# Layer norm, decayed recurrence mixer and int8 gated projection with residual

A Trainium2 kernel in raw Bass, and a series of changes to it. Each change is traced through the code, then its result is given.

The kernel walks 128 tiles of 128 tokens in numbered slots. Five engine programs run the same slots at different look-aheads: SP loads and stores rows, DVE does statistics, scans and combinations, ACT does normalising, scaling, copies and sigmoids, PE does transposes and products, and Pool does carries, reciprocal roots and the final gating. Slots -13 to -1 fill the pipeline, and in them, and in the `prepare(u)` that precedes each, the engines also turn, scale and split the mixer's weights into fp16 upper and lower halves. Weight preparation borrows the PSUM banks and the `gate` buffer that later slots use for other values. Every order between engines comes from counting semaphores that only grow, so each wait names the number of increments that must have landed.

## The reference

~~~python
import numpy as np
import jax
import jax.numpy as jnp
def _softmax(x, axis=-1):
    return jax.nn.softmax(x, axis=axis)
def _gelu(x):
    return jax.nn.gelu(x, approximate=True)
def _silu(x):
    return jax.nn.silu(x)
def _sigmoid(x):
    return jax.nn.sigmoid(x)
def _layernorm(x, axis=-1, eps=1e-05):
    m = jnp.mean(x, axis=axis, keepdims=True)
    v = jnp.var(x, axis=axis, keepdims=True)
    return (x - m) / jnp.sqrt(v + eps)
def _scatter_add(tgt, idx, src, axis=0):
    return tgt.at[idx].add(src)
def _segment_sum(src, seg, n):
    return jax.ops.segment_sum(src, seg, n)
kernel_name = 'mk_recurrent_d1_jaxref_r2_8f5a67'
def setup_inputs(seed: int=0):
    np.random.seed(seed)
    _w = jnp.asarray
    def _L0_attn_setup():
        import jax, jax.numpy as jnp
        import numpy as np
        from jax import lax
        B, S, H = (8, 2048, 512)
        key = jax.random.key(seed)
        ks = jax.random.split(key, 9)
        x = jax.random.normal(ks[0], (B, S, H), dtype=jnp.float32)
        time_decay = jax.random.normal(ks[1], (H,), dtype=jnp.float32) * 0.01
        time_mix_k = jnp.ones((H,), dtype=jnp.float32) * 0.5
        time_mix_v = jnp.ones((H,), dtype=jnp.float32) * 0.5
        time_mix_r = jnp.ones((H,), dtype=jnp.float32) * 0.5
        sc = 1.0 / np.sqrt(H)
        Wk = jax.random.uniform(ks[2], (H, H), jnp.float32, -sc, sc)
        Wv = jax.random.uniform(ks[3], (H, H), jnp.float32, -sc, sc)
        Wr = jax.random.uniform(ks[4], (H, H), jnp.float32, -sc, sc)
        Wo = jax.random.uniform(ks[5], (H, H), jnp.float32, -sc, sc)
        return {'x': x, 'time_decay': time_decay, 'time_mix_k': time_mix_k, 'time_mix_v': time_mix_v, 'time_mix_r': time_mix_r, 'Wk': Wk, 'Wv': Wv, 'Wr': Wr, 'Wo': Wo}
    _L0_attn_in = _L0_attn_setup()
    def _L0_ffn_setup():
        import jax, jax.numpy as jnp
        import numpy as np
        INT8_MAX = 127.0
        def _absmax_scale(x, axes):
            amax = jnp.max(jnp.abs(x), axis=axes, keepdims=True)
            return jnp.maximum(amax, 1e-12) / INT8_MAX
        key = jax.random.key(seed)
        k1, k2 = jax.random.split(key)
        lhs = jax.random.normal(k1, (4, 4096, 512), dtype=jnp.float32)
        rhs = jax.random.normal(k2, (512, 512), dtype=jnp.float32)
        return {'lhs': lhs, 'rhs': rhs}
    _L0_ffn_in = _L0_ffn_setup()
    _d = {'L0_attn_x': _L0_attn_in['x'], 'L0_attn_time_decay': _L0_attn_in['time_decay'], 'L0_attn_time_mix_k': _L0_attn_in['time_mix_k'], 'L0_attn_time_mix_v': _L0_attn_in['time_mix_v'], 'L0_attn_time_mix_r': _L0_attn_in['time_mix_r'], 'L0_attn_Wk': _L0_attn_in['Wk'], 'L0_attn_Wv': _L0_attn_in['Wv'], 'L0_attn_Wr': _L0_attn_in['Wr'], 'L0_attn_Wo': _L0_attn_in['Wo'], 'L0_ffn_rhs': _L0_ffn_in['rhs']}
    _x0 = _d['L0_attn_x']
    _d['L0_attn_x'] = jax.random.normal(jax.random.fold_in(jax.random.key(seed), 1), (8, 2048, 512), dtype=_x0.dtype)
    del _x0
    return _d
def reference(L0_attn_x, L0_attn_time_decay, L0_attn_time_mix_k, L0_attn_time_mix_v, L0_attn_time_mix_r, L0_attn_Wk, L0_attn_Wv, L0_attn_Wr, L0_attn_Wo, L0_ffn_rhs):
    def _L0_attn_ref(x, time_decay, time_mix_k, time_mix_v, time_mix_r, Wk, Wv, Wr, Wo):
        import jax, jax.numpy as jnp
        import numpy as np
        from jax import lax
        B, S, H = (8, 2048, 512)
        d = jnp.exp(-jnp.exp(time_decay))
        b, s, h = x.shape
        def step(state, xt):
            new_state = xt + state * d
            return (new_state, state)
        init = jnp.zeros((b, h), dtype=x.dtype)
        _, prev = lax.scan(step, init, jnp.swapaxes(x, 0, 1))
        prev = jnp.swapaxes(prev, 0, 1)
        k_in = x * time_mix_k + prev * (1.0 - time_mix_k)
        v_in = x * time_mix_v + prev * (1.0 - time_mix_v)
        r_in = x * time_mix_r + prev * (1.0 - time_mix_r)
        _k = jnp.einsum('bsh,oh->bso', k_in, Wk)
        v = jnp.einsum('bsh,oh->bso', v_in, Wv)
        r = jax.nn.sigmoid(jnp.einsum('bsh,oh->bso', r_in, Wr))
        out = r * jnp.einsum('bsh,oh->bso', v, Wo)
        return out
    def _L0_ffn_ref(lhs, rhs):
        import jax, jax.numpy as jnp
        import numpy as np
        INT8_MAX = 127.0
        def _absmax_scale(x, axes):
            amax = jnp.max(jnp.abs(x), axis=axes, keepdims=True)
            return jnp.maximum(amax, 1e-12) / INT8_MAX
        lhs_scale = _absmax_scale(lhs, (2,))
        rhs_scale = _absmax_scale(rhs, (0,))
        q_lhs = jnp.clip(jnp.round(lhs / lhs_scale), -INT8_MAX, INT8_MAX).astype(jnp.int8)
        q_rhs = jnp.clip(jnp.round(rhs / rhs_scale), -INT8_MAX, INT8_MAX).astype(jnp.int8)
        acc = jax.lax.dot_general(q_lhs, q_rhs, (((2,), (0,)), ((), ())), preferred_element_type=jnp.int32)
        return acc.astype(jnp.float32) * lhs_scale * rhs_scale
    x = L0_attn_x
    xn = _layernorm(x, axis=-1)
    s = _L0_attn_ref(xn, L0_attn_time_decay, L0_attn_time_mix_k, L0_attn_time_mix_v, L0_attn_time_mix_r, L0_attn_Wk, L0_attn_Wv, L0_attn_Wr, L0_attn_Wo)
    g = _silu(_L0_ffn_ref(xn, L0_ffn_rhs))
    x = x + s * g
    return x
_drawn_inputs = setup_inputs
def setup_inputs(seed=0):
    import zlib
    import numpy as np
    out = dict(_drawn_inputs(seed))
    spreads = {'L0_attn_time_mix_k': (0.5, 0.2),
     'L0_attn_time_mix_v': (0.5, 0.2),
     'L0_attn_time_mix_r': (0.5, 0.2)}
    factors = {'L0_attn_time_decay': 8.0}
    for name, (base, spread) in spreads.items():
        noise = np.random.default_rng([zlib.crc32(name.encode()), seed]).standard_normal(out[name].shape)
        drawn = base * np.exp(spread * noise) if base else spread * noise
        out[name] = jnp.asarray(drawn.astype(out[name].dtype))
    for name, factor in factors.items():
        out[name] = (out[name] * factor).astype(out[name].dtype)
    return out
~~~

## The kernel

This version passes the check below.

~~~python
from contextlib import ExitStack
import concourse.bass as bass
from concourse import mybir
F32 = mybir.dt.float32
I32 = mybir.dt.int32
I16 = mybir.dt.int16
F16 = mybir.dt.float16
BF16 = mybir.dt.bfloat16
ALU = mybir.AluOpType
ACT = mybir.ActivationFunctionType
AX_X = mybir.AxisListType.X
P = 128
GT = 4
RING = 16
MAGIC = 12582912.0
LOW_BASE = 16384.0
INT8_MAX = 127.0
EXPONENT = 0x7F800000
EPS = 1e-5
def mixer_kernel(nc, x, time_decay, mix_k, mix_v, mix_r, Wk, Wv, Wr, Wo, rhs, out):
    B, S, H = x.shape
    HC = H // P
    TB = S // P
    NT = B * TB
    SEQ = TB
    GTOK = GT * P
    assert HC == GT and TB == RING and H == 512 and GTOK == 512
    GS = TB // GT
    x_rows = x.rearrange("b s h -> (b s) h")
    out_rows = out.rearrange("b s h -> (b s) h")
    with ExitStack() as ctx:
        def sb(name, shape, dt=F32):
            return ctx.enter_context(nc.sbuf_tensor(name, shape, dt))
        def psum(name):
            return ctx.enter_context(nc.psum_tensor(name, [P, 512], F32))
        def sem(name):
            return ctx.enter_context(nc.semaphore(name))
        x_sb = sb("x_sb", [P, RING, H])
        xn = sb("xn", [P, 2 * GT, H])
        y = sb("y", [P, 2, H])
        bn = sb("bn", [P, 2, 6])
        mv = sb("mv", [P, 2, GT, 2])
        vpe = sb("vpe", [P, 2, GT])
        rstd = sb("rstd", [P, 2, GT])
        mrs = sb("mrs", [P, 2, GT])
        nmr = sb("nmr", [P, 2, GT])
        amax = sb("amax", [P, 2, GT])
        lscale = sb("lscale", [P, GS, GT])
        linv = sb("linv", [P, GS, GT])
        tv = sb("tv", [P, 2, GTOK])
        tr = sb("tr", [P, 2, GTOK])
        state = sb("state", [P, 2 * HC, GTOK + 1])
        v32 = sb("v32", [P, 2, GTOK])
        r32 = sb("r32", [P, 2, GTOK])
        v_hi = sb("v_hi", [P, 2, HC, GTOK], F16)
        v_lo = sb("v_lo", [P, 2, HC, GTOK], F16)
        r_hi = sb("r_hi", [P, 2, HC, GTOK], F16)
        r_lo = sb("r_lo", [P, 2, HC, GTOK], F16)
        qT = sb("qT", [P, 2 * GT, HC * P], BF16)
        gate = sb("gate", [P, 8, H])
        f1 = gate[:, 0:2, :]
        sf = gate[:, 2:4, :]
        sr = gate[:, 4:6, :]
        p2 = gate[:, 6:8, :]
        wvo_hi = sb("wvo_hi", [P, HC, H], F16)
        wvo_lo = sb("wvo_lo", [P, HC, H], F16)
        wr_hi = sb("wr_hi", [P, HC, H], F16)
        wr_lo = sb("wr_lo", [P, HC, H], F16)
        wq = sb("wq", [P, HC, H], BF16)
        rscale = sb("rscale", [P, H])
        ident = sb("ident", [P, P])
        neg_base = sb("neg_base", [P, 1])
        ident16 = sb("ident16", [P, P], BF16)
        magic = sb("magic", [P, 1])
        neg_half = sb("neg_half", [P, GT])
        minus_one = sb("minus_one", [P, GT])
        eps = sb("eps", [P, GT])
        zero = sb("zero", [P, 1])
        td = sb("td", [P, HC])
        decay = sb("decay", [P, HC])
        mix = sb("mix", [P, 2, HC])
        omix = sb("omix", [P, 2, HC])
        mabs = sb("mabs", [P, 2, HC])
        oabs = sb("oabs", [P, 2, HC])
        csum = sb("csum", [P, 2, HC])
        cinv = sb("cinv", [P, 2, HC])
        cpow = sb("cpow", [P, 2, HC])
        amix = sb("amix", [P, 2, HC])
        bmix = sb("bmix", [P, 2, HC])
        wmax = sb("wmax", [P, 5])
        wall = sb("wall", [P, 5])
        wbound = sb("wbound", [P, 2])
        wpow = sb("wpow", [P, 2])
        wrec = sb("wrec", [P, 2])
        wscale = sb("wscale", [P, 2])
        wback = sb("wback", [P, 2])
        wrow = sb("wrow", [P, 2, HC])
        wo_in, wr_in = gate[:, 0:HC, :], gate[:, HC:2 * HC, :]
        wv_in = sb("wv_in", [P, HC, H])
        rhs_in = sb("rhs_in", [P, HC, H])
        woT = sb("woT", [P, HC, H])
        colmax = sb("colmax", [P, H])
        colscale = sb("colscale", [P, HC])
        colinv = sb("colinv", [P, HC])
        R_ps, VO_ps, F_ps, Y_ps = psum("R_ps"), psum("VO_ps"), psum("F_ps"), psum("Y_ps")
        YT_ps = Y_ps[:, :].bitcast(BF16)[:, 0:H]
        XT_ps = [psum("XT0"), psum("XT1")]
        W_ps = [psum("W0"), psum("W1")]
        wr_banks = [Y_ps, W_ps[1], R_ps, VO_ps]
        wo_banks = [F_ps, W_ps[0], Y_ps, W_ps[1]]
        wvo_banks = [W_ps[0], W_ps[1], VO_ps, F_ps]
        x_loaded = [sem(f"x_loaded{r}") for r in range(RING)]
        out_stored = [sem(f"out_stored{r}") for r in range(RING)]
        wo_loaded, wv_loaded, wr_loaded, rhs_loaded = (sem(n) for n in ("wo_loaded", "wv_loaded", "wr_loaded", "rhs_loaded"))
        mix_loaded, td_loaded = sem("mix_loaded"), sem("td_loaded")
        ident_zero, ident_ready = sem("ident_zero"), sem("ident_ready")
        wo_turned, wr_turned, wvo_done = sem("wo_turned"), sem("wr_turned"), sem("wvo_done")
        woT_ready, prep_step = sem("woT_ready"), sem("prep_step")
        decay_half, decay_ready = sem("decay_half"), sem("decay_ready")
        consts_ready, mix_ready = sem("consts_ready"), sem("mix_ready")
        colmax_ready, colmax_turned, colscale_ready = sem("colmax_ready"), sem("colmax_turned"), sem("colscale_ready")
        scales_spread, rscale_ready, rhs_scaled = sem("scales_spread"), sem("rscale_ready"), sem("rhs_scaled")
        wr_max, wvo_max, wr_max_all, wvo_max_all = (sem(n) for n in ("wr_max", "wvo_max", "wr_max_all", "wvo_max_all"))
        wr_scale_ready, wvo_scale_ready, wr_hi_ready, wvo_hi_ready = (
            sem(n) for n in ("wr_scale_ready", "wvo_scale_ready", "wr_hi_ready", "wvo_hi_ready"))
        wr_ready, wvo_ready, wq_ready = sem("wr_ready"), sem("wvo_ready"), sem("wq_ready")
        bn_part, stats_done = sem("bn_part"), sem("stats_done")
        rstd_step, rstd_done = sem("rstd_step"), sem("rstd_done")
        xn_done, amax_done, lscale_done, linv_done = sem("xn_done"), sem("amax_done"), sem("lscale_done"), sem("linv_done")
        y_done, yT_done, q_done = sem("y_done"), sem("yT_done"), sem("q_done")
        xT_done, tmix_done, carry_done, scan_done = sem("xT_done"), sem("tmix_done"), sem("carry_done"), sem("scan_done")
        v32_done, r32_done = sem("v32_done"), sem("r32_done")
        v_hi_done, r_hi_done, v_lo_done, r_lo_done = sem("v_hi_done"), sem("r_hi_done"), sem("v_lo_done"), sem("r_lo_done")
        R_done, VO_done, F_done = sem("R_done"), sem("VO_done"), sem("F_done")
        sr_done, f1_done, sf_done, p2_done = sem("sr_done"), sem("f1_done"), sem("sf_done"), sem("p2_done")
        silu_done, prod_done, out_done = sem("silu_done"), sem("prod_done"), sem("out_done")
        block = ctx.enter_context(nc.Block())
        LEAD = 13
        WVO_HALVES = ((-3, 0), (-2, 1), (-1, 2), (-1, 3))
        def each_slot(eng, slot, prepare=lambda u: None):
            for u in range(-LEAD, 1):
                prepare(u)
                slot(u, u)
            with eng.Fori(0, B - 1) as b:
                for r in range(1, SEQ + 1):
                    slot(b * SEQ + r, r)
            for u in range((B - 1) * SEQ + 1, NT):
                slot(u, u)
        def live(u, ahead):
            return not isinstance(u, int) or 0 <= u + ahead < NT
        def filling(u):
            return isinstance(u, int) and u < -1
        def groups(u, r, ahead):
            return (u + ahead) // GT if isinstance(u, int) else (u - r) // GT + (r + ahead) // GT
        def wait(eng, semaphore, value):
            if not isinstance(value, int) or value > 0:
                eng.wait_ge(semaphore, value)
        @block.sync
        def _(sp):
            def prepare(u):
                if u == -11:
                    with nc.allow_non_contiguous_dma(reason="512 values, once"):
                        sp.dma_start(mix[:, 0, :], mix_v.rearrange("(c p) -> p c", p=P)).then_inc(mix_loaded, 16)
                        sp.dma_start(mix[:, 1, :], mix_r.rearrange("(c p) -> p c", p=P)).then_inc(mix_loaded, 16)
                        sp.dma_start(td[:, :], time_decay.rearrange("(c p) -> p c", p=P)).then_inc(td_loaded, 16)
                for at, tile, weight, loaded in ((-11, wr_in, Wr, wr_loaded), (-9, wo_in, Wo, wo_loaded),
                                                 (-7, wv_in, Wv, wv_loaded), (-6, rhs_in, rhs, rhs_loaded)):
                    if u == at:
                        sp.dma_start(tile[:, :, :], weight.rearrange("(c p) n -> p c n", p=P)).then_inc(loaded, 16)
            def slot(u, r):
                if live(u, 15):
                    ring = (r + 15) % RING
                    turns = (u + 15) // RING if isinstance(u, int) else (u - r) // RING + (r + 15) // RING
                    wait(sp, out_stored[ring], turns * 16)
                    sp.dma_start(x_sb[:, ring, :], x_rows[bass.ds((u + 15) * P, P), :]).then_inc(x_loaded[ring], 16)
                if live(u, 0):
                    wait(sp, out_done, u + 1)
                    sp.dma_start(out_rows[bass.ds(u * P, P), :], x_sb[:, r % RING, :]).then_inc(out_stored[r % RING], 16)
            slot(-LEAD - 2, -LEAD - 2)
            slot(-LEAD - 1, -LEAD - 1)
            each_slot(sp, slot, prepare)
            for ring in range(RING):
                sp.wait_ge(out_stored[ring], 16 * (NT // RING))
        @block.tensor
        def _(pe):
            pe.wait_ge(ident_ready, 2)
            def turn(source, blocks, banks, turned):
                for c in blocks:
                    for o in range(HC):
                        last = pe.transpose(banks[c][:, o * P:(o + 1) * P], source[:, o, c * P:(c + 1) * P], ident[:, :])
                    last.then_inc(turned, 1)
            def turn_weights(u):
                if u == -9:
                    pe.wait_ge(wr_loaded, 16)
                    turn(wr_in, range(HC), wr_banks, wr_turned)
                if u == -6:
                    pe.wait_ge(wo_loaded, 16)
                    turn(wo_in, (0, 1), wo_banks, wo_turned)
                if u == -5:
                    pe.wait_ge(wr_ready, 2)
                    turn(wo_in, (2, 3), wo_banks, wo_turned)
                if u == -2:
                    pe.wait_ge(rscale_ready, 1)
                if -5 <= u <= -2:
                    c = u + 5
                    pe.wait_ge(wv_loaded, 16)
                    pe.wait_ge(woT_ready, HC)
                    if u == -3:
                        pe.wait_ge(wr_ready, HC)
                    for i in range(HC):
                        last = pe.matmul(wvo_banks[c][:, :], wv_in[:, i, c * P:(c + 1) * P], woT[:, i, :],
                                         start=(i == 0), stop=(i == HC - 1))
                    last.then_inc(wvo_done, 1)
                if u == -4:
                    pe.wait_ge(wr_ready, 3)
                    pe.wait_ge(colmax_ready, 1)
                    for c in range(HC):
                        last = pe.transpose(R_ps[:, c * P:(c + 1) * P], colmax[:, c * P:(c + 1) * P], ident[:, :])
                    last.then_inc(colmax_turned, 1)
                if u == -3:
                    pe.wait_ge(colscale_ready, 1)
                    for bank, values in ((F_ps, colscale), (R_ps, colinv)):
                        for c in range(HC):
                            last = pe.transpose(bank[:, c * P:(c + 1) * P], values[:, c:c + 1].to_broadcast([P, P]), ident[:, :])
                    last.then_inc(scales_spread, 1)
            def fp32_product(bank, hi, lo, w_hi, w_lo, g, j, hi_done, lo_done, group_end):
                cols = slice(j * P, (j + 1) * P)
                for c in range(HC):
                    if j == 0:
                        wait(pe, hi_done, group_end - HC + c + 1)
                        wait(pe, lo_done, group_end - HC + c + 1)
                    pe.matmul(bank[:, :], hi[:, g, c, cols], w_hi[:, c, :], start=(c == 0), stop=False)
                    pe.matmul(bank[:, :], hi[:, g, c, cols], w_lo[:, c, :], start=False, stop=False)
                    last = pe.matmul(bank[:, :], lo[:, g, c, cols], w_hi[:, c, :], start=False, stop=(c == HC - 1))
                return last
            def slot(u, r):
                if live(u, 1):
                    j = (r + 1) % GT
                    g = ((r + 1) // GT) % 2
                    group_end = u + 1 - j + GT
                    if isinstance(u, int) and u == -1:
                        pe.wait_ge(wr_ready, HC)
                        pe.wait_ge(rhs_scaled, 1)
                    wait(pe, sr_done, u + 1)
                    fp32_product(R_ps, r_hi, r_lo, wr_hi, wr_lo, g, j, r_hi_done, r_lo_done, group_end).then_inc(R_done, 1)
                    if isinstance(u, int) and u == -1:
                        pe.wait_ge(wvo_ready, HC)
                    wait(pe, p2_done, u + 1)
                    fp32_product(VO_ps, v_hi, v_lo, wvo_hi, wvo_lo, g, j, v_hi_done, v_lo_done, group_end).then_inc(VO_done, 1)
                if live(u, 6):
                    c = (r + 6) % GT
                    g = ((r + 6) // GT) % 2
                    wait(pe, xn_done, u + 6 - c + GT)
                    wait(pe, scan_done, u + 5)
                    for j in range(GT):
                        last = pe.transpose(XT_ps[r % 2][:, j * P:(j + 1) * P], xn[:, g * GT + j, c * P:(c + 1) * P], ident[:, :])
                    last.then_inc(xT_done, 1)
                if filling(u):
                    turn_weights(u)
                if live(u, 4):
                    wait(pe, y_done, u + 5)
                    wait(pe, q_done, u + 4)
                    for c in range(HC):
                        last = pe.transpose(YT_ps[:, c * P:(c + 1) * P],
                                            y[:, r % 2, :].bitcast(BF16)[:, 2 * c * P:2 * (c + 1) * P:2], ident16[:, :])
                    last.then_inc(yT_done, 1)
                if live(u, 1):
                    if isinstance(u, int) and u == -1:
                        pe.wait_ge(wq_ready, 1)
                    wait(pe, q_done, u + 2)
                    wait(pe, f1_done, u + 1)
                    for c in range(HC):
                        last = pe.matmul(F_ps[:, :], qT[:, (r + 1) % (2 * GT), c * P:(c + 1) * P], wq[:, c, :],
                                         start=(c == 0), stop=(c == HC - 1))
                    last.then_inc(F_done, 1)
            each_slot(pe, slot)
        @block.scalar
        def _(act):
            def prepare(u):
                if u == -9:
                    act.wait_ge(td_loaded, 16)
                    act.activation(td[:, :], td[:, :], ACT.Exp).then_inc(decay_half, 1)
                    act.wait_ge(decay_half, 1)
                    act.activation(decay[:, :], td[:, :], ACT.Exp, scale=-1.0).then_inc(decay_ready, 1)
                if u == -6:
                    act.wait_ge(wr_scale_ready, 1)
                    for c in range(HC):
                        act.wait_ge(wr_turned, c + 1)
                        act.activation(wr_hi[:, c, :], wr_banks[c][:, :], ACT.Copy, scale=wrow[:, 1, c:c + 1]).then_inc(wr_hi_ready, 1)
                if u == -2:
                    act.wait_ge(scales_spread, 1)
                    act.copy(rscale[:, :], F_ps[:, :]).then_inc(rscale_ready, 1)
                for at, c in WVO_HALVES:
                    if u == at:
                        act.wait_ge(wvo_scale_ready, 1)
                        act.wait_ge(wvo_done, c + 1)
                        act.activation(wvo_hi[:, c, :], wvo_banks[c][:, :], ACT.Copy, scale=wrow[:, 0, c:c + 1]).then_inc(wvo_hi_ready, 1)
            def mix_x(u, r):
                c, p = (r + 5) % GT, (r + 5) % 2
                wait(act, xT_done, u + 6)
                wait(act, r32_done, u + 4)
                act.activation(tr[:, p, :], XT_ps[p][:, :], ACT.Copy, scale=amix[:, 1, c:c + 1])
                act.activation(tv[:, p, :], XT_ps[p][:, :], ACT.Copy, scale=amix[:, 0, c:c + 1]).then_inc(tmix_done, 1)
            def upper_halves(u, r):
                c, g, p = (r + 5) % GT, ((r + 5) // GT) % 2, (r + 5) % 2
                wait(act, r32_done, u + 6)
                act.copy(r_hi[:, g, c, :], r32[:, p, :]).then_inc(r_hi_done, 1)
                wait(act, v32_done, u + 6)
                act.copy(v_hi[:, g, c, :], v32[:, p, :]).then_inc(v_hi_done, 1)
            def integers(u, r):
                wait(act, yT_done, u + 4)
                act.activation(qT[:, (r + 3) % (2 * GT), :], YT_ps.bitcast(I16), ACT.Identity,
                               bias=neg_base[:, 0:1]).then_inc(q_done, 1)
            def normalise(u, r):
                j, g, ring = (r + 9) % GT, ((r + 9) // GT) % 2, (r + 9) % RING
                wait(act, rstd_done, groups(u, r, 9) + 1)
                act.activation(xn[:, g * GT + j, :], x_sb[:, ring, :], ACT.Identity, bias=nmr[:, g, j:j + 1],
                               scale=rstd[:, g, j:j + 1]).then_inc(xn_done, 1)
            def scale_rows(u, r):
                j, g = (r + 4) % GT, ((r + 4) // GT) % GS
                wait(act, linv_done, groups(u, r, 4) + 1)
                act.activation(y[:, r % 2, :], xn[:, (g % 2) * GT + j, :], ACT.Identity, bias=magic[:, 0:1],
                               scale=linv[:, g, j:j + 1]).then_inc(y_done, 1)
            def slot(u, r):
                if filling(u):
                    if live(u, 9):
                        normalise(u, r)
                    if u == -5:
                        for c in range(HC):
                            act.wait_ge(wo_turned, c + 1)
                            act.copy(woT[:, c, :], wo_banks[c][:, :]).then_inc(woT_ready, 1)
                    if -6 <= u <= -3:
                        mix_x(u + 1, r + 1)
                    if live(u, 5):
                        upper_halves(u, r)
                    if live(u, 3):
                        integers(u, r)
                    if live(u, 4):
                        scale_rows(u, r)
                    return
                if live(u, 5):
                    mix_x(u, r)
                if live(u, 3):
                    integers(u, r)
                if live(u, 9):
                    normalise(u, r)
                if live(u, 4):
                    scale_rows(u, r)
                if live(u, 0):
                    wait(act, f1_done, u + 1)
                    wait(act, out_done, u)
                    act.activation(sf[:, r % 2, :], f1[:, r % 2, :], ACT.Sigmoid).then_inc(sf_done, 1)
                if live(u, 5):
                    upper_halves(u, r)
                if live(u, 1):
                    wait(act, R_done, u + 2)
                    act.activation(sr[:, (r + 1) % 2, :], R_ps[:, :], ACT.Sigmoid, scale=wback[:, 1:2]).then_inc(sr_done, 1)
            each_slot(act, slot, prepare)
        @block.vector
        def _(dve):
            steps = [0]
            def then(instruction):
                steps[0] += 1
                instruction.then_inc(prep_step, 1)
                dve.wait_ge(prep_step, steps[0])
            dve.memset(neg_half[:, :], -0.5)
            dve.memset(minus_one[:, :], -1.0)
            dve.memset(eps[:, :], EPS)
            dve.memset(zero[:, :], 0.0)
            dve.memset(magic[:, :], MAGIC + LOW_BASE)
            dve.memset(neg_base[:, :], -LOW_BASE).then_inc(consts_ready, 1)
            def largest(w, at):
                return dve.tensor_reduce(wmax[:, at:at + 1], w.rearrange("p c n -> p (c n)"), AX_X, ALU.max, apply_absolute_value=True)
            def weight_scale(m, done):
                one = slice(m, m + 1)
                then(dve.tensor_scalar(wpow[:, one], wbound[:, one], 1e-30, None, ALU.max))
                then(dve.tensor_scalar(wpow[:, one].bitcast(I32), wpow[:, one].bitcast(I32), EXPONENT, None, ALU.bitwise_and))
                then(dve.reciprocal(wrec[:, one], wpow[:, one]))
                dve.tensor_scalar(wback[:, one], wpow[:, one], 2.0 ** -14, None, ALU.mult)
                then(dve.tensor_scalar(wscale[:, one], wrec[:, one], 2.0 ** 14, None, ALU.mult))
                dve.tensor_scalar(wrow[:, m, :], cinv[:, m, :], wscale[:, one], None, ALU.mult).then_inc(done, 1)
            def lower_half(lo, bank, hi, scale, c, hi_ready, ready):
                dve.wait_ge(hi_ready, c + 1)
                dve.scalar_tensor_tensor(out=lo, in0=bank[:, :], scalar=scale, in1=hi,
                                         op0=ALU.mult, op1=ALU.subtract).then_inc(ready, 1)
            def prepare(u):
                if u == -9:
                    dve.wait_ge(mix_loaded, 32)
                    then(dve.tensor_scalar(omix[:, :, :], mix[:, :, :], -1.0, 1.0, ALU.mult, ALU.add))
                    dve.scalar_tensor_tensor(out=mabs[:, :, :], in0=mix[:, :, :], scalar=-1.0, in1=mix[:, :, :], op0=ALU.mult, op1=ALU.max)
                    then(dve.scalar_tensor_tensor(out=oabs[:, :, :], in0=omix[:, :, :], scalar=-1.0, in1=omix[:, :, :], op0=ALU.mult, op1=ALU.max))
                    then(dve.tensor_tensor(csum[:, :, :], mabs[:, :, :], oabs[:, :, :], ALU.add))
                    then(dve.tensor_scalar(csum[:, :, :].bitcast(I32), csum[:, :, :].bitcast(I32), EXPONENT, None, ALU.bitwise_and))
                    then(dve.tensor_scalar(cinv[:, :, :], csum[:, :, :], 2.0, None, ALU.mult))
                    then(dve.reciprocal(cpow[:, :, :], cinv[:, :, :]))
                    dve.tensor_tensor(amix[:, :, :], mix[:, :, :], cpow[:, :, :], ALU.mult)
                    dve.tensor_tensor(bmix[:, :, :], omix[:, :, :], cpow[:, :, :], ALU.mult).then_inc(mix_ready, 1)
                    dve.tensor_reduce(wmax[:, 1:2], cinv[:, 1, :], AX_X, ALU.max)
                    dve.tensor_reduce(wmax[:, 2:3], cinv[:, 0, :], AX_X, ALU.max)
                    dve.wait_ge(wr_loaded, 16)
                    largest(wr_in, 0).then_inc(wr_max, 1)
                if u == -8:
                    dve.wait_ge(wr_max_all, 1)
                    then(dve.tensor_tensor(wbound[:, 1:2], wall[:, 0:1], wall[:, 1:2], ALU.mult))
                    weight_scale(1, wr_scale_ready)
                    dve.wait_ge(wo_loaded, 16)
                    largest(wo_in, 3)
                for at, c in ((-7, 0), (-7, 1), (-4, 2), (-4, 3)):
                    if u == at:
                        lower_half(wr_lo[:, c, :], wr_banks[c], wr_hi[:, c, :], wrow[:, 1, c:c + 1], c, wr_hi_ready, wr_ready)
                if u == -5:
                    dve.wait_ge(wv_loaded, 16)
                    largest(wv_in[:, :, :], 4).then_inc(wvo_max, 1)
                if u == -4:
                    dve.wait_ge(rhs_loaded, 16)
                    dve.tensor_reduce(colmax[:, :], rhs_in[:, :, :].rearrange("p c n -> p n c"), AX_X, ALU.max,
                                      apply_absolute_value=True).then_inc(colmax_ready, 1)
                if u == -3:
                    dve.wait_ge(wvo_max_all, 1)
                    then(dve.scalar_tensor_tensor(out=wbound[:, 0:1], in0=wall[:, 3:4], scalar=float(H), in1=wall[:, 4:5],
                                                  op0=ALU.mult, op1=ALU.mult))
                    then(dve.tensor_tensor(wbound[:, 0:1], wbound[:, 0:1], wall[:, 2:3], ALU.mult))
                    weight_scale(0, wvo_scale_ready)
                    dve.wait_ge(colmax_turned, 1)
                    then(dve.tensor_reduce(colscale[:, :], R_ps[:, :].rearrange("p (c k) -> p c k", k=P), AX_X, ALU.max))
                    then(dve.tensor_scalar(colscale[:, :], colscale[:, :], 1e-12, 1.0 / INT8_MAX, ALU.max, ALU.mult))
                    dve.reciprocal(colinv[:, :], colscale[:, :]).then_inc(colscale_ready, 1)
                if u == -2:
                    dve.wait_ge(scales_spread, 1)
                    for c in range(HC):
                        last = dve.tensor_tensor(rhs_in[:, c, :], rhs_in[:, c, :], R_ps[:, :], ALU.mult)
                    last.then_inc(rhs_scaled, 1)
                for at, c in WVO_HALVES:
                    if u == at:
                        lower_half(wvo_lo[:, c, :], wvo_banks[c], wvo_hi[:, c, :], wrow[:, 0, c:c + 1], c, wvo_hi_ready, wvo_ready)
                if u == -1:
                    dve.wait_ge(rhs_scaled, 1)
                    dve.tensor_scalar(wq[:, :, :], rhs_in[:, :, :], MAGIC, MAGIC, ALU.add, ALU.subtract).then_inc(wq_ready, 1)
            def scan(u, r):
                c, g, p = (r + 5) % GT, ((r + 5) // GT) % 2, (r + 5) % 2
                st = state[:, g * HC + c, :]
                if isinstance(u, int) and u == -5:
                    dve.wait_ge(decay_ready, 1)
                wait(dve, tmix_done, u + 6)
                wait(dve, carry_done, u + 6)
                dve.tensor_tensor_scan(st[:, 1:GTOK + 1], decay[:, c:c + 1].to_broadcast([P, GTOK]), XT_ps[p][:, :],
                                       st[:, 0:1], ALU.mult, ALU.add).then_inc(scan_done, 1)
            def mixes(u, r):
                c, g, p = (r + 5) % GT, ((r + 5) // GT) % 2, (r + 5) % 2
                before = state[:, g * HC + c, 0:GTOK]
                wait(dve, scan_done, u + 6)
                wait(dve, r_lo_done, u + 5)
                wait(dve, v_hi_done, u + 5)
                if isinstance(u, int) and u < 0:
                    wait(dve, v_lo_done, u + 5)
                dve.scalar_tensor_tensor(out=r32[:, p, :], in0=before, scalar=bmix[:, 1, c:c + 1], in1=tr[:, p, :],
                                         op0=ALU.mult, op1=ALU.add).then_inc(r32_done, 1)
                dve.scalar_tensor_tensor(out=v32[:, p, :], in0=before, scalar=bmix[:, 0, c:c + 1], in1=tv[:, p, :],
                                         op0=ALU.mult, op1=ALU.add).then_inc(v32_done, 1)
            def lower_half_v(u, r):
                c, g, p = (r + 5) % GT, ((r + 5) // GT) % 2, (r + 5) % 2
                wait(dve, v_hi_done, u + 6)
                dve.tensor_tensor(v_lo[:, g, c, :], v32[:, p, :], v_hi[:, g, c, :], ALU.subtract).then_inc(v_lo_done, 1)
            def row_sums(u, r):
                ring, p = (r + 13) % RING, (r + 13) % 2
                turns = (u + 13) // RING if isinstance(u, int) else (u - r) // RING + (r + 13) // RING
                wait(dve, x_loaded[ring], turns * 16 + 16)
                dve.bn_stats(bn[:, p, :], x_sb[:, ring, :]).then_inc(bn_part, 1)
            def row_moments(u, r):
                dve.bn_aggr(mv[:, ((r + 13) // GT) % 2, (r + 13) % GT, :], bn[:, (r + 13) % 2, :]).then_inc(stats_done, 1)
            def row_maximum(u, r):
                ja, ga, gs = (r + 8) % GT, ((r + 8) // GT) % 2, ((r + 8) // GT) % GS
                wait(dve, xn_done, u + 9)
                dve.tensor_reduce(amax[:, ga, ja:ja + 1], xn[:, ga * GT + ja, :], AX_X, ALU.max,
                                  apply_absolute_value=True).then_inc(amax_done, 1)
                if ja == GT - 1:
                    wait(dve, amax_done, u + 9)
                    dve.tensor_scalar(lscale[:, gs, :], amax[:, ga, :], 1e-12, 1.0 / INT8_MAX, ALU.max, ALU.mult).then_inc(lscale_done, 1)
                    wait(dve, lscale_done, groups(u, r, 8) + 1)
                    dve.reciprocal(linv[:, gs, :], lscale[:, gs, :]).then_inc(linv_done, 1)
            def slot(u, r):
                if live(u, 0):
                    wait(dve, F_done, u + 1)
                    if isinstance(u, int) and u == 0:
                        dve.wait_ge(rscale_ready, 1)
                    dve.scalar_tensor_tensor(out=f1[:, r % 2, :], in0=F_ps[:, :], scalar=lscale[:, (r // GT) % GS, r % GT:r % GT + 1],
                                             in1=rscale[:, :], op0=ALU.mult, op1=ALU.mult).then_inc(f1_done, 1)
                if filling(u):
                    if live(u, 5):
                        scan(u, r)
                        mixes(u, r)
                    row_sums(u, r)
                    if live(u, 8):
                        row_maximum(u, r)
                    wait(dve, bn_part, u + 14)
                    row_moments(u, r)
                    return
                if live(u, 13):
                    row_sums(u, r)
                if live(u, 5):
                    scan(u, r)
                if live(u, 13):
                    wait(dve, bn_part, u + 14)
                if live(u, 5):
                    mixes(u, r)
                if live(u, 13):
                    row_moments(u, r)
                if live(u, 8):
                    row_maximum(u, r)
                if live(u, 5):
                    lower_half_v(u, r)
                if live(u, 1):
                    wait(dve, sr_done, u + 2)
                    wait(dve, VO_done, u + 2)
                    wait(dve, out_done, u)
                    dve.scalar_tensor_tensor(out=p2[:, (r + 1) % 2, :], in0=VO_ps[:, :], scalar=wback[:, 0:1],
                                             in1=sr[:, (r + 1) % 2, :], op0=ALU.mult, op1=ALU.mult).then_inc(p2_done, 1)
            each_slot(dve, slot, prepare)
        @block.gpsimd
        def _(pool):
            pool.memset(ident[:, :], 0.0).then_inc(ident_zero, 1)
            pool.wait_ge(ident_zero, 1)
            pool.affine_select(out=ident[:, :], in_=ident[:, :], compare_op=ALU.not_equal, fill=1.0, base=0,
                               pattern=[[-1, P]], channel_multiplier=1).then_inc(ident_ready, 1)
            pool.memset(ident16[:, :], 0.0).then_inc(ident_zero, 1)
            pool.wait_ge(ident_zero, 2)
            pool.affine_select(out=ident16[:, :], in_=ident16[:, :], compare_op=ALU.not_equal, fill=1.0, base=0,
                               pattern=[[-1, P]], channel_multiplier=1).then_inc(ident_ready, 1)
            pool.wait_ge(consts_ready, 1)
            def over_partitions(result, one, mine, all_done):
                pool.wait_ge(mine, 1)
                pool.partition_all_reduce(result, one, P, bass.bass_isa.ReduceOp.max).then_inc(all_done, 1)
            for c in range(HC):
                pool.memset(state[:, c, 0:1], 0.0).then_inc(carry_done, 1)
            def prepare(u):
                if u == -9:
                    over_partitions(wall[:, 0:3], wmax[:, 0:3], wr_max, wr_max_all)
                if u == -5:
                    over_partitions(wall[:, 3:5], wmax[:, 3:5], wvo_max, wvo_max_all)
            def slot(u, r):
                if live(u, 5) and not (isinstance(u, int) and u + 5 < HC):
                    c, g = (r + 5) % GT, ((r + 5) // GT) % 2
                    wait(pool, scan_done, u + 2)
                    if (r + 5) % SEQ < GT:
                        pool.tensor_tensor(state[:, g * HC + c, 0:1], zero[:, :], zero[:, :], ALU.add).then_inc(carry_done, 1)
                    else:
                        pool.tensor_tensor(state[:, g * HC + c, 0:1], state[:, (1 - g) * HC + c, GTOK:GTOK + 1], zero[:, :], ALU.add).then_inc(carry_done, 1)
                if live(u, 0):
                    wait(pool, sf_done, u + 1)
                    pool.tensor_tensor(sf[:, r % 2, :], sf[:, r % 2, :], f1[:, r % 2, :], ALU.mult).then_inc(silu_done, 1)
                    wait(pool, p2_done, u + 1)
                    wait(pool, silu_done, u + 1)
                    pool.tensor_tensor(sf[:, r % 2, :], sf[:, r % 2, :], p2[:, r % 2, :], ALU.mult).then_inc(prod_done, 1)
                    wait(pool, prod_done, u + 1)
                    pool.tensor_tensor(x_sb[:, r % RING, :], x_sb[:, r % RING, :], sf[:, r % 2, :], ALU.add).then_inc(out_done, 1)
                if live(u, 5):
                    c, g, p = (r + 5) % GT, ((r + 5) // GT) % 2, (r + 5) % 2
                    wait(pool, r_hi_done, u + 6)
                    pool.tensor_tensor(r_lo[:, g, c, :], r32[:, p, :], r_hi[:, g, c, :], ALU.subtract).then_inc(r_lo_done, 1)
                    if filling(u):
                        wait(pool, v_hi_done, u + 6)
                        pool.tensor_tensor(v_lo[:, g, c, :], v32[:, p, :], v_hi[:, g, c, :], ALU.subtract).then_inc(v_lo_done, 1)
                if live(u, 13) and (r + 13) % GT == GT - 1:
                    g = ((r + 13) // GT) % 2
                    n = groups(u, r, 13)
                    wait(pool, stats_done, u + 14)
                    pool.tensor_tensor(vpe[:, g, :], mv[:, g, :, 1], eps[:, :], ALU.add).then_inc(rstd_step, 1)
                    wait(pool, rstd_step, n * 3 + 1)
                    pool.tensor_tensor(rstd[:, g, :], vpe[:, g, :], neg_half[:, :], ALU.pow).then_inc(rstd_step, 1)
                    wait(pool, rstd_step, n * 3 + 2)
                    pool.tensor_tensor(mrs[:, g, :], mv[:, g, :, 0], rstd[:, g, :], ALU.mult).then_inc(rstd_step, 1)
                    wait(pool, rstd_step, n * 3 + 3)
                    pool.tensor_tensor(nmr[:, g, :], mrs[:, g, :], minus_one[:, :], ALU.mult).then_inc(rstd_done, 1)
            each_slot(pool, slot, prepare)
_INS = ["L0_attn_x", "L0_attn_time_decay", "L0_attn_time_mix_k", "L0_attn_time_mix_v", "L0_attn_time_mix_r",
        "L0_attn_Wk", "L0_attn_Wv", "L0_attn_Wr", "L0_attn_Wo", "L0_ffn_rhs"]
def kernel(**inputs):
    import numpy as _np
    import concourse.bacc as _bacc
    from concourse.bass_utils import run_bass_kernel_spmd as _run
    nc = _bacc.Bacc("TRN2", target_bir_lowering=False, num_devices=1)
    arrays, args = {}, []
    for name in _INS:
        a = _np.ascontiguousarray(inputs[name])
        arrays[f"in_{name}_dram"] = a
        args.append(nc.dram_tensor(f"in_{name}_dram", a.shape, mybir.dt.from_np(a.dtype), kind="ExternalInput").ap())
    out = nc.dram_tensor("out_dram", inputs["L0_attn_x"].shape, F32, kind="ExternalOutput").ap()
    mixer_kernel(nc, *args, out)
    r = _run(nc, [arrays], core_ids=[0])
    return r.results[0]["out_dram"]
~~~

## The check

Each version is built for the chip and then run in the instruction-level simulator with its race detector on. The run must end, and the outputs must be finite and agree with the reference within bounds. A version can fail by a data race (a PSUM bank conflict among them), a semaphore race, a deadlock, NaN or inf, wrong values, a read of memory that it has not written, or a refusal by the build. The simulator fills memory that was never written with NaN and refuses most reads of bytes that still belong to an earlier tile.

## Change 1, to the kernel above

~~~diff
--- before.py
+++ after.py
@@ -76,6 +76,7 @@
         minus_one = sb("minus_one", [P, GT])
         eps = sb("eps", [P, GT])
         zero = sb("zero", [P, 1])
+        early_sigmoid = sb("early_sigmoid", [P, 1])
         td = sb("td", [P, HC])
         decay = sb("decay", [P, HC])
         mix = sb("mix", [P, 2, HC])
@@ -282,7 +283,9 @@
                     act.activation(td[:, :], td[:, :], ACT.Exp).then_inc(decay_half, 1)
                     act.wait_ge(decay_half, 1)
                     act.activation(decay[:, :], td[:, :], ACT.Exp, scale=-1.0).then_inc(decay_ready, 1)
-                if u == -6:
+                    act.wait_ge(consts_ready, 1)
+                    act.activation(early_sigmoid[:, :], zero[:, :], ACT.Sigmoid)
+                if u == -5:
                     act.wait_ge(wr_scale_ready, 1)
                     for c in range(HC):
                         act.wait_ge(wr_turned, c + 1)
@@ -405,7 +408,7 @@
                     weight_scale(1, wr_scale_ready)
                     dve.wait_ge(wo_loaded, 16)
                     largest(wo_in, 3)
-                for at, c in ((-7, 0), (-7, 1), (-4, 2), (-4, 3)):
+                for at, c in ((-5, 0), (-5, 1), (-4, 2), (-4, 3)):
                     if u == at:
                         lower_half(wr_lo[:, c, :], wr_banks[c], wr_hi[:, c, :], wrow[:, 1, c:c + 1], c, wr_hi_ready, wr_ready)
                 if u == -5:
~~~

The change adds an `early_sigmoid` buffer, has ACT wait on `consts_ready` and run a Sigmoid over `zero` after `decay`, and moves the `wr_hi` copies to `u == -5` and the first two `wr_lo` subtractions to `u == -5`. Two things are to be checked: whether `zero` is written before the new Sigmoid reads it, and whether `amix` is ordered before the first `mix_x` reads it.

The memset of `zero` is the fourth of six memsets that DVE issues first, and `.then_inc(consts_ready, 1)` sits on the sixth. The Trainium skill's PSUM page gives VectorE a strict FIFO queue, so ACT's `act.wait_ge(consts_ready, 1)`, directly before the Sigmoid, covers `zero`.

DVE writes `amix` in `prepare(-9)`. ACT first reads it in slot -6, through `mix_x(u + 1, r + 1)`. There the `r32_done` value is -1, which `wait` drops, and `xT_done` must reach 1. PE posts that after `xn_done` reaches 4, which ACT's own `normalise` calls of slots -9 to -6 supply. Those need `rstd_done` at 1, which Pool posts in slot -10 after `stats_done` reaches 4, the `bn_aggr` of DVE's slot -10. DVE issues that before `prepare(-9)`.

The wait on `wr_scale_ready`, posted by DVE in `prepare(-8)`, now stands in ACT's `prepare(-5)`, behind slot -6. DVE can still be short of its write of `amix` when the `tr` activation reads `amix[:, 1, c:c + 1]`. That read races with the write of `amix`.

Verdict: it fails with a data race.

Result: the version failed with a data race.

~~~text
RaceCondition: Single-core race (core 0)
READ(amix) without proper synchronization with prior op WRITE(amix) which is DVE instruction #22, but this READ is only synchronized with DVE instructions through #14.
Prior Instruction I-2863 : DVE TensorTensor wait:S[prep_step]>=6 out=[dt.float32@amix_set:[[8, 128], [1, 8]]] in=[dt.float32@mix_set:[[8, 128], [1, 8]], dt.float32@cpow_set:[[8, 128], [1, 8]]] op=AluOpType.mult 
Current Instruction I-2131 : ACT Activation wait:S[xT_done]>=1 out=[dt.float32@tr_set:[[1024, 128], [1, 512]]] in=[dt.float32@XT0_set:[[512, 128], [1, 512]], 0, dt.float32@amix_set+4:[[8, 128], [1, 1]], 0] func=ActivationFunctionType.Copy 
~~~

## Change 2, to the kernel above

~~~diff
--- before.py
+++ after.py
@@ -76,6 +76,7 @@
         minus_one = sb("minus_one", [P, GT])
         eps = sb("eps", [P, GT])
         zero = sb("zero", [P, 1])
+        early_sigmoid = sb("early_sigmoid", [P, 1])
         td = sb("td", [P, HC])
         decay = sb("decay", [P, HC])
         mix = sb("mix", [P, 2, HC])
@@ -282,7 +283,8 @@
                     act.activation(td[:, :], td[:, :], ACT.Exp).then_inc(decay_half, 1)
                     act.wait_ge(decay_half, 1)
                     act.activation(decay[:, :], td[:, :], ACT.Exp, scale=-1.0).then_inc(decay_ready, 1)
-                if u == -6:
+                    act.activation(early_sigmoid[:, :], zero[:, :], ACT.Sigmoid)
+                if u == -5:
                     act.wait_ge(wr_scale_ready, 1)
                     for c in range(HC):
                         act.wait_ge(wr_turned, c + 1)
@@ -329,6 +331,8 @@
                         for c in range(HC):
                             act.wait_ge(wo_turned, c + 1)
                             act.copy(woT[:, c, :], wo_banks[c][:, :]).then_inc(woT_ready, 1)
+                    if u == -6:
+                        act.wait_ge(mix_ready, 1)
                     if -6 <= u <= -3:
                         mix_x(u + 1, r + 1)
                     if live(u, 5):
@@ -405,7 +409,7 @@
                     weight_scale(1, wr_scale_ready)
                     dve.wait_ge(wo_loaded, 16)
                     largest(wo_in, 3)
-                for at, c in ((-7, 0), (-7, 1), (-4, 2), (-4, 3)):
+                for at, c in ((-5, 0), (-5, 1), (-4, 2), (-4, 3)):
                     if u == at:
                         lower_half(wr_lo[:, c, :], wr_banks[c], wr_hi[:, c, :], wrow[:, 1, c:c + 1], c, wr_hi_ready, wr_ready)
                 if u == -5:
~~~

The change adds a Sigmoid from `zero` into `early_sigmoid` after `decay`, moves the `wr_hi` copies and first two `wr_lo` subtractions to `u == -5`, and has ACT wait on `mix_ready` at `u == -6`. Two things are to be checked: whether `amix` is ordered before the first `mix_x` reads it, and whether the memset of `zero` is ordered before the Sigmoid reads it.

DVE writes `amix`, then `bmix`, and the `bmix` instruction carries `.then_inc(mix_ready, 1)`. VectorE's queue is strict FIFO, so `mix_ready` at 1 stands behind both writes. ACT waits for that value in slot -6, directly before the first `mix_x(u + 1, r + 1)`. The read of `amix` is ordered.

`zero` is written by DVE's fourth memset, which increments nothing. The next increment on DVE's queue is `consts_ready`, on the sixth memset. On ACT, slots -13 to -10 issue nothing, because `live(u, 9)` is false for them. In `prepare(-9)` ACT waits for `td_loaded`, which an SP transfer posts, and for `decay_half`, which ACT's own first Exp posts. Then comes the Sigmoid over `zero`.

Neither wait leads back to any DVE instruction, so ACT may read `zero` before the memset has written it: a data race on `zero`. The result goes only into `early_sigmoid`, off the path to `out`, so a chip's output would not be harmed; the race detector's rule is broken all the same.

Verdict: it fails with a data race.

Result: the version failed with a data race.

~~~text
RaceCondition: Single-core race (core 0)
READ(zero) without proper synchronization with prior op WRITE(zero) which is DVE instruction #4, but this READ is only synchronized with DVE instructions through #0.
Prior Instruction I-2830 : DVE Memset out=[dt.float32@zero_set:[[1, 128], [1, 1]]] mode=Const constant=0 
Current Instruction I-2120 : ACT Activation out=[dt.float32@early_sigmoid_set:[[1, 128], [1, 1]]] in=[dt.float32@zero_set:[[1, 128], [1, 1]], 0, 1, 0] func=ActivationFunctionType.Sigmoid 
~~~

## Change 3, to the kernel above

~~~diff
--- before.py
+++ after.py
@@ -405,7 +405,7 @@
                     weight_scale(1, wr_scale_ready)
                     dve.wait_ge(wo_loaded, 16)
                     largest(wo_in, 3)
-                for at, c in ((-7, 0), (-7, 1), (-4, 2), (-4, 3)):
+                for at, c in ((-5, 0), (-5, 1), (-4, 2), (-4, 3)):
                     if u == at:
                         lower_half(wr_lo[:, c, :], wr_banks[c], wr_hi[:, c, :], wrow[:, 1, c:c + 1], c, wr_hi_ready, wr_ready)
                 if u == -5:
~~~

The change moves DVE's subtractions for `wr_lo` chunks 0 and 1 from `u == -7` to `u == -5`, leaving ACT's `wr_hi` copies at `u == -6`. Two things are to be checked: whether `Y_ps` and `W_ps[1]` keep the turned `Wr` until those subtractions have read them, and whether the waits among PE, ACT and DVE on `wr_ready`, `wo_turned` and `wr_hi_ready` form no cycle.

`wr_banks` puts chunk 0 of the turned `Wr` in `Y_ps` and chunk 1 in `W_ps[1]`. PE's next write to either is `turn(wo_in, (2, 3), wo_banks, wo_turned)` at `u == -5`, since `wo_banks[2]` is `Y_ps` and `wo_banks[3]` is `W_ps[1]`; its turns at `u == -6` use `F_ps` and `W_ps[0]`. In front of that write stands `pe.wait_ge(wr_ready, 2)`. Each of these two `lower_half` calls adds 1 to `wr_ready`, chunk 0 first, so the value 2 means both subtractions have read their banks.

Before its subtractions in `prepare(-5)`, DVE needs `xn_done` up to 3, from ACT's slots -9 to -7, and `wr_hi_ready` up to 2. ACT posts four of the latter in `prepare(-6)`, after `wr_scale_ready` from DVE's `prepare(-8)` and `wr_turned` 4 from PE's slot -9. Then `wr_ready` 2 frees PE, PE raises `wo_turned` to 4, and ACT copies `woT` in slot -5.

Every wait points to an earlier step: ACT -6, DVE -5, PE -5, ACT -5. There is no circle.

Verdict: it passes the check.

Result: the version passed the check.

## Change 4, to the kernel above

~~~diff
--- before.py
+++ after.py
@@ -76,6 +76,7 @@
         minus_one = sb("minus_one", [P, GT])
         eps = sb("eps", [P, GT])
         zero = sb("zero", [P, 1])
+        early_sigmoid = sb("early_sigmoid", [P, 1])
         td = sb("td", [P, HC])
         decay = sb("decay", [P, HC])
         mix = sb("mix", [P, 2, HC])
@@ -282,7 +283,9 @@
                     act.activation(td[:, :], td[:, :], ACT.Exp).then_inc(decay_half, 1)
                     act.wait_ge(decay_half, 1)
                     act.activation(decay[:, :], td[:, :], ACT.Exp, scale=-1.0).then_inc(decay_ready, 1)
-                if u == -6:
+                    act.wait_ge(consts_ready, 1)
+                    act.activation(early_sigmoid[:, :], zero[:, :], ACT.Sigmoid)
+                if u == -5:
                     act.wait_ge(wr_scale_ready, 1)
                     for c in range(HC):
                         act.wait_ge(wr_turned, c + 1)
@@ -329,6 +332,8 @@
                         for c in range(HC):
                             act.wait_ge(wo_turned, c + 1)
                             act.copy(woT[:, c, :], wo_banks[c][:, :]).then_inc(woT_ready, 1)
+                    if u == -6:
+                        act.wait_ge(mix_ready, 1)
                     if -6 <= u <= -3:
                         mix_x(u + 1, r + 1)
                     if live(u, 5):
~~~

The change adds a Sigmoid over `zero` behind a `consts_ready` wait, moves ACT's `wr_hi` copies from `u == -6` to `u == -5`, and adds an ACT wait on `mix_ready` at `u == -6`. Two things are to be checked: whether ACT can reach the moved copies while DVE waits on `wr_hi_ready` at `u == -7`, and whether `amix` is ordered before the first `mix_x` reads it.

In `prepare(-7)` DVE's two `lower_half` calls wait for `wr_hi_ready` 1 and 2, which ACT now posts in `prepare(-5)`. Before that ACT runs slots -9 to -6. Their `normalise` calls need `rstd_done` 1, which Pool derives from DVE's slot -10. Slot -6 also needs `mix_ready` 1, from DVE's `prepare(-9)`, and `xT_done` 1, which PE posts once ACT's own `xn_done` is 4.

In `prepare(-5)` ACT needs `wr_scale_ready` 1, from DVE's `prepare(-8)`, and `wr_turned` 4, from PE's slot -9, up to which PE awaits only `ident_ready` and `wr_loaded`. Everything DVE supplies was issued before `prepare(-7)`, so ACT reaches the copies while DVE waits, and the four increments release it.

For `amix`, the increment of `mix_ready` is on the `bmix` write, directly behind the `amix` write in VectorE's strict FIFO queue. ACT's wait for 1 stands directly before the first `mix_x` in slot -6. The new Sigmoid likewise follows `consts_ready`, posted two memsets after `zero`.

Verdict: it passes the check.

Result: the version passed the check.

## Change 5, on top of change 4

~~~diff
--- before.py
+++ after.py
@@ -410,7 +410,7 @@
                     weight_scale(1, wr_scale_ready)
                     dve.wait_ge(wo_loaded, 16)
                     largest(wo_in, 3)
-                for at, c in ((-7, 0), (-7, 1), (-4, 2), (-4, 3)):
+                for at, c in ((-5, 0), (-5, 1), (-4, 2), (-4, 3)):
                     if u == at:
                         lower_half(wr_lo[:, c, :], wr_banks[c], wr_hi[:, c, :], wrow[:, 1, c:c + 1], c, wr_hi_ready, wr_ready)
                 if u == -5:
~~~

The change moves DVE's subtractions for `wr_lo` chunks 0 and 1 from `u == -7` to `u == -5`, the slot in which ACT now makes `wr_hi`. Two things are to be checked: whether `Y_ps` and `W_ps[1]` keep the turned `Wr` until `wr_ready` reaches 2, and whether ACT can finish the `wr_hi` copies without anything DVE issues after its `wr_hi_ready` waits.

PE turns `Wr` in slot -9, chunk 0 into `Y_ps` and chunk 1 into `W_ps[1]`. Its turns at `u == -6` go to `F_ps` and `W_ps[0]`, and its `xn` transposes to `XT_ps`. At `u == -5` it writes `Y_ps` and `W_ps[1]` again, behind `pe.wait_ge(wr_ready, 2)`. DVE adds 1 per `lower_half`, and each one first waits for `wr_hi_ready` at `c + 1`. At 2, ACT's copy and DVE's subtraction have both read each of the two banks.

ACT's `prepare(-5)` waits for `wr_scale_ready` 1, posted in DVE's `prepare(-8)`, and `wr_turned` 1 to 4, posted in PE's slot -9. In slot -6 ACT needed `mix_ready` from DVE's `prepare(-9)` and `xT_done` 1, which PE issues ahead of its turns at `u == -6`.

All of these precede DVE's subtractions, so ACT posts four `wr_hi_ready` unaided. DVE then raises `wr_ready` to 2, PE raises `wo_turned` to 4, and ACT's `woT` copies in slot -5 follow the `wr_hi` copies. The chain runs one way.

Verdict: it passes the check.

Result: the version passed the check.
